# Rework of the kernel's tail: separate residual buffers for the last four token tiles, all eight PSUM banks for the final output projection and FFN, and tail work moved to the scalar engine

A Trainium2 kernel in raw Bass for eight cores, reviewed for correctness before it was run.

## The reference

~~~python
import numpy as np
import jax
import jax.numpy as jnp
def _softmax(x, axis=-1):
    return jax.nn.softmax(x, axis=axis)
def _gelu(x):
    return jax.nn.gelu(x, approximate=True)
def _silu(x):
    return jax.nn.silu(x)
def _sigmoid(x):
    return jax.nn.sigmoid(x)
def _layernorm(x, axis=-1, eps=1e-5):
    m = jnp.mean(x, axis=axis, keepdims=True)
    v = jnp.var(x, axis=axis, keepdims=True)
    return (x - m) / jnp.sqrt(v + eps)
def _scatter_add(tgt, idx, src, axis=0):
    return tgt.at[idx].add(src)
def _segment_sum(src, seg, n):
    return jax.ops.segment_sum(src, seg, n)
kernel_name = 'mk_seq_postln_d1_jaxref_1024_49daa0'
def setup_inputs(seed: int = 0):
    np.random.seed(seed)
    _w = jnp.asarray
    def _L0_attn_setup():
        import jax, jax.numpy as jnp
        import numpy as np
        HEADS = 16
        EPS = 1e-06
        key = jax.random.key(seed)
        k0, k1, k2, k3, k4 = jax.random.split(key, 5)
        b, t, dim = (2, 2048, 1024)
        scale = 0.02
        return {'hidden_states': jax.random.normal(k0, (b, t, dim), dtype=jnp.float32), 'Wq': jax.random.normal(k1, (dim, dim), dtype=jnp.float32) * scale, 'Wk': jax.random.normal(k2, (dim, dim), dtype=jnp.float32) * scale, 'Wv': jax.random.normal(k3, (dim, dim), dtype=jnp.float32) * scale, 'Wo': jax.random.normal(k4, (dim, dim), dtype=jnp.float32) * scale}
    _L0_attn_in = _L0_attn_setup()
    def _L0_ffn_setup():
        import jax, jax.numpy as jnp
        import numpy as np
        B, S, IN, OUT = (4, 8192, 1024, 1024)
        EPS = 1e-06
        def _xla_quantized_matmul(x2d, weight_q, weight_scale):
            amax = jnp.max(jnp.abs(x2d), axis=-1, keepdims=True)
            x_scale = jnp.maximum(amax, EPS) / 127.0
            x_q = jnp.clip(jnp.round(x2d / x_scale), -128, 127).astype(jnp.int8)
            acc = jax.lax.dot_general(x_q, weight_q, (((1,), (1,)), ((), ())), preferred_element_type=jnp.int32)
            return acc.astype(jnp.float32) * x_scale * weight_scale[None, :]
        key = jax.random.key(seed)
        k1, k2, k3, k4 = jax.random.split(key, 4)
        x = jax.random.normal(k1, (B, S, IN), dtype=jnp.float32)
        weight_q = jax.random.randint(k2, (OUT, IN), -128, 128, dtype=jnp.int32).astype(jnp.int8)
        weight_scale = jax.random.uniform(k3, (OUT,), dtype=jnp.float32, minval=0.001, maxval=0.01)
        bias = jax.random.normal(k4, (OUT,), dtype=jnp.float32) * 0.01
        return {'x': x, 'weight_q': weight_q, 'weight_scale': weight_scale, 'bias': bias}
    _L0_ffn_in = _L0_ffn_setup()
    _d = {
        "L0_attn_hidden_states": _L0_attn_in["hidden_states"],
        "L0_attn_Wq": _L0_attn_in["Wq"],
        "L0_attn_Wk": _L0_attn_in["Wk"],
        "L0_attn_Wv": _L0_attn_in["Wv"],
        "L0_attn_Wo": _L0_attn_in["Wo"],
        "L0_ffn_weight_q": _L0_ffn_in["weight_q"],
        "L0_ffn_weight_scale": _L0_ffn_in["weight_scale"],
        "L0_ffn_bias": _L0_ffn_in["bias"],
    }
    _x0 = _d["L0_attn_hidden_states"]
    _d["L0_attn_hidden_states"] = jax.random.normal(jax.random.fold_in(jax.random.key(seed), 1), (8, 2048, 1024), dtype=_x0.dtype)
    del _x0
    return _d
def reference(L0_attn_hidden_states, L0_attn_Wq, L0_attn_Wk, L0_attn_Wv, L0_attn_Wo, L0_ffn_weight_q, L0_ffn_weight_scale, L0_ffn_bias):
    def _L0_attn_ref(hidden_states, Wq, Wk, Wv, Wo):
        import jax, jax.numpy as jnp
        import numpy as np
        HEADS = 16
        EPS = 1e-06
        b, t, dim = hidden_states.shape
        h = HEADS
        d = dim // h
        def proj(W):
            return (hidden_states @ W.T).reshape(b, t, h, d).transpose(0, 2, 1, 3)
        q = proj(Wq) * d ** (-0.5)
        k = proj(Wk)
        v = proj(Wv)
        s = jnp.einsum('bhqd,bhkd->bhqk', q, k)
        attn = 1.0 + s + 0.5 * s * s
        causal = jnp.tril(jnp.ones((t, t), dtype=bool))
        attn = jnp.where(causal, attn, 0.0)
        o = jnp.einsum('bhqk,bhkd->bhqd', attn, v)
        z = jnp.sum(attn, axis=-1, keepdims=True) + EPS
        o = o / z
        y = o.transpose(0, 2, 1, 3).reshape(b, t, dim)
        return y @ Wo.T
    def _L0_ffn_ref(x, weight_q, weight_scale, bias):
        import jax, jax.numpy as jnp
        import numpy as np
        B, S, IN, OUT = (4, 8192, 1024, 1024)
        EPS = 1e-06
        def _xla_quantized_matmul(x2d, weight_q, weight_scale):
            amax = jnp.max(jnp.abs(x2d), axis=-1, keepdims=True)
            x_scale = jnp.maximum(amax, EPS) / 127.0
            x_q = jnp.clip(jnp.round(x2d / x_scale), -128, 127).astype(jnp.int8)
            acc = jax.lax.dot_general(x_q, weight_q, (((1,), (1,)), ((), ())), preferred_element_type=jnp.int32)
            return acc.astype(jnp.float32) * x_scale * weight_scale[None, :]
        orig_shape = x.shape
        x2d = x.reshape(-1, orig_shape[-1])
        out = _xla_quantized_matmul(x2d, weight_q, weight_scale)
        out = out.reshape(*orig_shape[:-1], out.shape[-1])
        out = out + bias
        return out
    x = L0_attn_hidden_states
    x = _layernorm(x + _L0_attn_ref(x, L0_attn_Wq, L0_attn_Wk, L0_attn_Wv, L0_attn_Wo), axis=-1)
    x = _layernorm(x + _L0_ffn_ref(x, L0_ffn_weight_q, L0_ffn_weight_scale, L0_ffn_bias), axis=-1)
    return x
~~~

## The kernel before

This version passed the check below.

~~~python
import contextlib
import numpy as np
import concourse.bass as bass
import concourse.mybir as mybir
from concourse.bass_utils import run_bass_kernel_spmd
F32 = mybir.dt.float32
F16 = mybir.dt.float16
I8 = mybir.dt.int8
AF = mybir.ActivationFunctionType
ALU = mybir.AluOpType
AX = mybir.AxisListType
NCORES = 8
T = 2048
D = 1024
H = 16
NT = T // 128
NCH = D // 128
NP = H // 2
QC = T // 512
RSQRT2 = 0.7071067811865476
QSCALE = 0.125
EPS_Z = 1e-6
EPS_LN = 1e-5
HMAGIC = 1536.0
INV1024 = 1.0 / 1024.0
INV127 = 1.0 / 127.0
NU = 4
LOOK = 3
NB = 6
STEP_US = 0.86
SLOT_US = 0.215
QRING = 8
NX1 = 4
WRING = 7
VB = 130
VROW = NP * VB
SUM_DOWN = 2.0 ** -11
class Sem:
    def __init__(self, handle, name):
        self.h = handle
        self.n = 0
        self.name = name
class Prog:
    ENGINES = ("sync", "gpsimd", "tensor", "scalar", "vector")
    def __init__(self, nc, stack):
        self.nc = nc
        self.stack = stack
        self.q = {e: [] for e in self.ENGINES}
        self.passed = {}
        self.done = {e: self.sem("done_" + e) for e in ("gpsimd", "tensor", "scalar", "vector")}
    def sem(self, name):
        return Sem(self.stack.enter_context(self.nc.semaphore(name)), name)
    def _queue(self, eng, fn, waits, sem, k):
        todo = []
        for tok in waits:
            if tok is None:
                continue
            s, v = tok
            key = (eng, s.name)
            if v <= 0 or self.passed.get(key, 0) >= v:
                continue
            self.passed[key] = v
            todo.append((s, v))
        self.q[eng].append((todo, fn, sem, k))
    def op(self, eng, fn, waits=(), inc=True):
        s = self.done[eng]
        self._queue(eng, fn, waits, s if inc else None, 1)
        if inc:
            s.n += 1
        return (s, s.n)
    def dma(self, eng, fn, sem, waits=()):
        self._queue(eng, fn, waits, sem, 16)
        sem.n += 16
        return (sem, sem.n)
    def emit(self):
        def play(eng, todo):
            for waits, fn, sem, k in todo:
                for s, v in waits:
                    eng.wait_ge(s.h, v)
                inst = fn(eng)
                if sem is not None:
                    inst.then_inc(sem.h, k)
        with self.nc.Block() as block:
            for name in self.ENGINES:
                todo = self.q[name]
                if not todo:
                    continue
                getattr(block, name)(lambda eng, todo=todo: play(eng, todo))
def build_nc():
    nc = bass.Bass("TRN2", target_bir_lowering=False,
                   dynamic_dma_scratch_size=4096)
    d_xtok = nc.dram_tensor("x_tok", [T, D], F32, kind="ExternalInput").ap()
    d_xT = nc.dram_tensor("xT", [QC, 128, NCH * 512], F32, kind="ExternalInput").ap()
    d_wq = nc.dram_tensor("wq", [NP, 128, D], F32, kind="ExternalInput").ap()
    d_wk = nc.dram_tensor("wk", [NP, 128, D], F32, kind="ExternalInput").ap()
    d_wv = nc.dram_tensor("wv", [2, 128, NCH * 512], F32, kind="ExternalInput").ap()
    d_wo = nc.dram_tensor("wo", [2, 128, NCH * 512], F32, kind="ExternalInput").ap()
    d_wf = nc.dram_tensor("wf", [2, 128, NCH * 512], I8, kind="ExternalInput").ap()
    d_wsb = nc.dram_tensor("wsb", [128, D], F32, kind="ExternalInput").ap()
    d_biasb = nc.dram_tensor("biasb", [128, D], F32, kind="ExternalInput").ap()
    d_cst = nc.dram_tensor("cst", [128, 1216], F16, kind="ExternalInput").ap()
    d_out = nc.dram_tensor("out", [T, D], F32, kind="ExternalOutput").ap()
    d_z = nc.dram_tensor("zscr", [NB, 1024], F32, kind="Internal").ap()
    ctx = contextlib.ExitStack()
    P = Prog(nc, ctx)
    place = [4224]
    def sb(name, cols, dt, at=None, parts=128):
        size = cols * {F32: 4, F16: 2, I8: 1}[dt]
        if at is None:
            at = place[0]
            place[0] += (size + 31) // 32 * 32
        return nc.alloc_sbuf_tensor_at(name, [parts, cols], dt, offset=at)
    kT = sb("kT", NP * T, F16)
    vx = sb("vx", NT * VROW, F16)
    qT = sb("qT", QRING * 512, F16)
    slot = [sb(f"slot{i}", NCH * 512, F16) for i in range(3)]
    wr = sb("wr", WRING * D, F16)
    wv = sb("wv_sb", 2 * NCH * 512, F16)
    wo = sb("wo_sb", 2 * NCH * 512, F16)
    wf = sb("wf_sb", 2 * NCH * 512, F16)
    x1 = [sb(f"x1{i}", D, F32) for i in range(NX1)]
    ub = [sb(f"u{i}", 1024, F16) for i in range(NU)]
    osb = [sb(f"osb{i}", 1024, F32) for i in range(2)] + x1
    rzb = [sb(f"rzb{i}", 512, F32) for i in range(2)]
    rzb += [sb(f"rzb{i + 2}", 512, F32, at=place[0] + 2048 * i) for i in range(4)]
    xq = [sb(f"xq{i}", D, F16) for i in range(2)]
    xqT = [sb(f"xqT{i}", D, F16) for i in range(2)]
    wsb = sb("wsb_sb", D, F32)
    biasb = sb("biasb_sb", D, F32)
    bs = [sb(f"bs{i}", VROW, F16) for i in range(2)]
    cst = sb("cst_sb", 1216, F16)
    consts = sb("consts", 8, F32)
    zg = [sb(f"zg{i}", 16, F32, parts=64) for i in range(NB)]
    rz = [sb(f"rz{i}", 16, F32, parts=64) for i in range(NB)]
    stat = sb("stat", 16 * NT, F32)
    junk = sb("junk", D, I8)
    tri2, ident = cst[:, 0:256], cst[:, 256:384]
    sel, fold, step = cst[:, 384:576], cst[:, 576:704], cst[:, 704:1216]
    x_slot = [1, 0, 2, 1]
    o_slot = [1, 0, 2, 0]
    assert place[0] <= nc.sbuf_usable_end, place[0]
    c_rs = consts[:, 0:1]
    c_eps = consts[:, 1:2]
    def st(i):
        return lambda a, b: stat[:, i * NT + a: i * NT + b]
    (S1a, S1b, SQ, MX, MN, M1, V1, MSQ, XS, RQ, S2, MM2, D1, S2a, S2b, SQ2) = [
        st(i) for i in range(16)]
    ps = [ctx.enter_context(nc.psum_tensor(f"ps{i}", [128, 1024], F32)) for i in range(2)]
    oab = ctx.enter_context(nc.psum_tensor("oab", [128, 1024], F32))
    fb = [ctx.enter_context(nc.psum_tensor(f"fb{i}", [128, 512], F32)) for i in range(2)]
    sem_c = {}
    tok_c = {}
    def load_c(name, dst, src):
        sem_c[name] = P.sem("c_" + name)
        tok_c[name] = P.dma("sync", lambda e: e.dma_start(dst[:, :], src), sem_c[name])
    load_c("cst", cst, d_cst)
    P.op("vector", lambda e: e.memset(consts[:, 0:1], RSQRT2), inc=False)
    P.op("vector", lambda e: e.memset(consts[:, 1:2], EPS_LN), inc=False)
    vx_ones = vx[:, :].rearrange("p (b g) -> p b g", g=VB)[:, :, 64:66]
    t_const = P.op("vector", lambda e: e.memset(vx_ones, 1.0))
    tok_x = {}
    def xs(c, fi, a=0, b=512):
        return slot[x_slot[c]][:, fi * 512 + a: fi * 512 + b]
    def load_x(c, pieces, waits=()):
        w = NCH // pieces
        for i in range(pieces):
            s = P.sem(f"x{c}_{i}")
            a, b = i * w * 512, (i + 1) * w * 512
            t = P.dma("gpsimd", lambda e, c=c, a=a, b=b: e.dma_start(
                slot[x_slot[c]][:, a:b], d_xT[c, :, a:b]), s, waits)
            for fi in range(i * w, (i + 1) * w):
                tok_x[(c, fi)] = t
    tok_w = {}
    ring_order = [(c, w, j) for c in range(QC) for w in ("wk", "wq") for j in range(NP)]
    ring_place = {key: i % WRING for i, key in enumerate(ring_order)}
    ring_used = {}
    ring_next = [0]
    sem_ring = [P.sem(f"ring{i}") for i in range(WRING)]
    def load_ring():
        i = ring_next[0]
        if i >= len(ring_order):
            return
        before = None
        if i >= WRING:
            before = ring_used.get(ring_order[i - WRING])
            if before is None:
                return
        ring_next[0] += 1
        c, w, j = ring_order[i]
        src = (d_wk if w == "wk" else d_wq)[j]
        k = i % WRING
        tok_w[ring_order[i]] = P.dma("gpsimd", lambda e: e.dma_start(
            wr[:, k * D:(k + 1) * D], src), sem_ring[k], [before])
    def load_w2(name, dst, src, half, pieces, waits=()):
        w = NCH // pieces
        for i in range(pieces):
            s = P.sem(f"{name}{half}_{i}")
            a, b = i * w * 512, (i + 1) * w * 512
            t = P.dma("gpsimd", lambda e, a=a, b=b: e.dma_start(
                dst[:, half * NCH * 512 + a: half * NCH * 512 + b], src[half, :, a:b]), s, waits)
            for fi in range(i * w, (i + 1) * w):
                tok_w[(name, half, fi)] = t
    load_ring()
    load_x(0, 4)
    for j in range(WRING - 1):
        load_ring()
    bank = {"n": 0, "free": [None, None]}
    def take():
        i = bank["n"] % 2
        bank["n"] += 1
        run_until(lambda: not callable(bank["free"][i]))
        return fb[i], i, bank["free"][i]
    def mm8(out, pairs, waits, box, per=2):
        n = len(pairs)
        for i, (lhs, rhs, w) in enumerate(pairs):
            tok = P.op("tensor", lambda e, lhs=lhs, rhs=rhs, i=i: e.matmul(
                out, lhs, rhs, start=(i == 0), stop=(i == n - 1)),
                list(w) + (list(waits) if i == 0 else []), inc=(i == n - 1))
            if i == n - 1:
                box.append(tok)
            if i % per == per - 1:
                yield per
    evac_q = {}
    evac_k = {}
    evac_v = {}
    t_slast = {}
    t_xdone = {}
    def proj_qk(c, p, which):
        if which == "wq" and c * NP + p >= QRING:
            while t_slast.get(c * NP + p - QRING) is None:
                yield 0
        bk, bi, free = take()
        r = ring_place[(c, which, p)]
        pairs = []
        for fi in range(NCH):
            pairs.append((wr[:, r * D + fi * 128: r * D + (fi + 1) * 128], xs(c, fi),
                          [tok_x[(c, fi)], tok_w[(c, which, p)]]))
        box = []
        yield from mm8(bk[:, :], pairs, [free], box)
        ring_used[(c, which, p)] = box[0]
        t_xdone[c] = box[0]
        load_ring()
        if which == "wk":
            dst = kT[:, p * T + c * 512: p * T + (c + 1) * 512]
            tok = P.op("vector", lambda e: e.tensor_copy(dst, bk[:, :]), [box[0]])
            evac_k[(c, p)] = tok
        else:
            s = (c * NP + p) % QRING
            dst = qT[:, s * 512:(s + 1) * 512]
            tok = P.op("vector", lambda e: e.tensor_scalar(dst, bk[:, :], QSCALE, None, ALU.mult),
                       [box[0], t_slast.get(c * NP + p - QRING)])
            evac_q[(c, p)] = tok
        bank["free"][bi] = tok
    def proj_v(c, tt, half):
        kt = c * 4 + tt
        bk, bi, free = take()
        pairs = []
        for fi in range(NCH):
            pairs.append((xs(c, fi, tt * 128, (tt + 1) * 128),
                          wv[:, (half * NCH + fi) * 512:(half * NCH + fi + 1) * 512],
                          [tok_x[(c, fi)], tok_w[("wv", half, fi)]]))
        box = []
        yield from mm8(bk[:, :], pairs, [free], box)
        t_xdone[c] = box[0]
        base = kt * VROW + half * 4 * VB
        dst = vx[:, base: base + 4 * VB].rearrange("p (q g) -> p q g", g=VB)
        src = bk[:, :].rearrange("p (q a d) -> p q a d", a=2, d=64)
        P.op("vector", lambda e: e.tensor_copy(dst[:, :, 0:64], src[:, :, 0, :]), [box[0]], inc=False)
        tok = P.op("vector", lambda e: e.tensor_copy(dst[:, :, 66:130], src[:, :, 1, :]))
        evac_v[(c, tt, half)] = tok
        bank["free"][bi] = tok
    t_bs = {}
    def block_sums(c):
        for a, b in ((0, 3 * VB), (3 * VB, 6 * VB), (6 * VB, 8 * VB)):
            bk, bi, free = take()
            waits = [free, tok_c["cst"], t_const] + [evac_v[(c, tt, half)] for tt in range(4)
                                                     for half in range(2)]
            for j in range(4):
                kt = 4 * c + j
                tok = P.op("tensor", lambda e, j=j, kt=kt, bk=bk, a=a, b=b: e.matmul(
                    bk[:, 0:b - a], sel[:, 63 - j:191 - j], vx[:, kt * VROW + a: kt * VROW + b],
                    start=(j == 0), stop=(j == 3 and c == 0)), waits, inc=(j == 3 and c == 0))
                waits = []
                if j % 2:
                    yield 2
            if c:
                tok = P.op("tensor", lambda e, bk=bk, a=a, b=b: e.matmul(
                    bk[:, 0:b - a], fold, bs[(c - 1) % 2][:, a:b], start=False, stop=True),
                    [t_bs[c - 1]])
            dst = bs[c % 2]
            t = P.op("vector", lambda e, bk=bk, a=a, b=b: e.tensor_copy(dst[:, a:b], bk[:, 0:b - a]),
                     [tok, t_oconst.get(c - 2)])
            t = P.op("vector", lambda e, bk=bk, a=a, b=b: e.tensor_tensor(
                dst[64:128, a:b], bk[64:128, 0:b - a], dst[64:128, a:b], ALU.subtract), [t])
            bank["free"][bi] = t
        t_bs[c] = t
    t_oconst = {}
    clock = {"now": 0.0, "n": 0}
    later = []
    def at(delay, fn):
        later.append((clock["now"] + delay, clock["n"], fn))
        clock["n"] += 1
        later.sort(key=lambda x: x[:2])
    def run_later():
        while later and later[0][0] <= clock["now"]:
            later.pop(0)[2]()
    def run_until(there):
        while not there():
            clock["now"] = max(clock["now"], later[0][0])
            later.pop(0)[2]()
    t_u = {}
    t_sq = {}
    t_o = {}
    t_s = {}
    t_oev = [None, None]
    t_buf = {}
    t_norm = {}
    sem_zg = [P.sem(f"zg{i}") for i in range(NB)]
    sem_zs = [P.sem(f"zs{i}") for i in range(NB)]
    sem_zb = [P.sem(f"zb{i}") for i in range(NB)]
    sem_mv = [P.sem(f"mv{i}") for i in range(NB)]
    t_ofree = {}
    def u_tiles(c):
        out = [([(kt, 0, 512, 0)], 512, 0) for kt in range(4 * c)]
        out.append(([(4 * c, 0, 512, 0)], 512, 128))
        out.append(([(4 * c + 2, 256, 256, 0)], 256, 128))
        out.append(([(4 * c + 3, 384, 128, 0), (4 * c + 1, 128, 384, 128)], 512, 256))
        return out
    gu = [0]
    def attention(c):
        seq = []
        for p in range(NP):
            tiles = u_tiles(c)
            for i, (subs, cols, diag) in enumerate(tiles):
                seq.append((p, i, len(tiles), subs, cols, diag, gu[0]))
                gu[0] += 1
        def scores(p, i, n, subs, cols, diag, g):
            pt = ps[g % 2]
            s = (c * NP + p) % QRING
            waits = [t_sq.get(g - 2), evac_q[(c, p)]]
            for k, (kt, qo, w, col) in enumerate(subs):
                waits.append(evac_k[(kt // 4, p)])
                for ab in range(2):
                    r = ab * 64
                    last = ab == 1 and k == len(subs) - 1
                    tok = P.op("tensor", lambda e, r=r, kt=kt, qo=qo, w=w, col=col, ab=ab: e.matmul(
                        pt[:, ab * 512 + col: ab * 512 + col + w],
                        kT[r:r + 64, p * T + kt * 128: p * T + (kt + 1) * 128],
                        qT[r:r + 64, s * 512 + qo: s * 512 + qo + w],
                        start=True, stop=True, tile_position=(r, 0)), waits, inc=last)
                    waits = []
            t_s[g] = tok
            if i == n - 1:
                t_slast[c * NP + p] = tok
            u = ub[g % NU]
            src = pt[:, :].rearrange("p (a w) -> p a w", a=2)[:, :, 0:cols]
            dst = u[:, :].rearrange("p (a w) -> p a w", a=2)[:, :, 0:cols]
            tok = P.op("scalar", lambda e: e.activation(dst, src, AF.Square, bias=c_rs, scale=RSQRT2),
                       [t_s[g], t_o.get(g - NU), t_const])
            t_sq[g] = tok
            if diag:
                ud = u[:, :].rearrange("p (a w) -> p a w", a=2)[:, :, 0:diag]
                def mask():
                    t_u[g] = P.op("vector", lambda e: e.scalar_tensor_tensor(
                        ud, ud, 0.5, tri2[:, None, 0:diag].broadcast_to([128, 2, diag]),
                        ALU.add, ALU.mult), [t_sq[g], tok_c["cst"]])
                at(1.0, mask)
            else:
                t_u[g] = tok
        def outputs(p, i, n, subs, cols, diag, g):
            u = ub[g % NU]
            run_until(lambda: g in t_u)
            waits = [t_u[g]]
            if i == 0:
                for ab in range(2):
                    base = p * VB + ab * 2
                    t_oconst[c] = P.op("tensor", lambda e, ab=ab, base=base: e.matmul(
                        oab[:, ab * 512: ab * 512 + 512], bs[c % 2][:, base: base + 128], step,
                        start=True, stop=False), [t_oev[ab], t_bs[c], t_const])
            for k, (kt, qo, w, col) in enumerate(subs):
                for ab in range(2):
                    base = kt * VROW + p * VB + ab * 2
                    last = ab == 1 and k == len(subs) - 1
                    tok = P.op("tensor", lambda e, base=base, qo=qo, w=w, col=col, ab=ab, k=k: e.matmul(
                        oab[:, ab * 512 + qo: ab * 512 + qo + w],
                        vx[:, base: base + 128],
                        u[:, ab * 512 + col: ab * 512 + col + w],
                        start=False, stop=(i == n - 1 and k == len(subs) - 1)),
                        waits + [evac_v[(kt // 4, kt % 4, p // 4)]], inc=last)
                    waits = []
            t_o[g] = tok
            if i == n - 1:
                finish(c * NP + p, p, tok)
        def finish(k, p, tok):
            b = k % (NB if c == 0 else 2)
            before = t_buf.get(b)
            if before:
                run_until(lambda: before[0] in t_norm)
                before = t_norm[before[0]]
            t_buf[b] = (k,)
            t_oev[0] = P.op("scalar", lambda e: e.copy(osb[b][:, 0:512], oab[:, 0:512]),
                            [tok, before])
            t_oev[1] = P.op("vector", lambda e: e.tensor_copy(osb[b][:, 512:1024], oab[:, 512:1024]),
                            [tok, before])
            P.dma("sync", lambda e: e.dma_start(zg[b][0:32, :], osb[b][64:65, 0:512]),
                  sem_zg[b], [t_oev[0], before])
            tz = P.dma("sync", lambda e: e.dma_start(zg[b][32:64, :], osb[b][62:63, 512:1024]),
                       sem_zg[b], [t_oev[1]])
            tm = P.dma("sync", lambda e: e.dma_start(
                osb[b][64:128, 0:512], osb[b][64:128, 512:1024]), sem_mv[b], [tz])
            def invert():
                t = P.op("vector", lambda e: e.tensor_scalar(
                    zg[b][:, :], zg[b][:, :], EPS_Z, None, ALU.add), [tz])
                t = P.op("vector", lambda e: e.reciprocal(rz[b][:, :], zg[b][:, :]), [t])
                ts = P.dma("sync", lambda e: e.dma_start(d_z[b], rz[b][:, :]), sem_zs[b],
                           [t, before])
                P.dma("sync", lambda e: e.dma_start(
                    rzb[b][0:64, :], d_z[b, 0:512][None, :].broadcast_to([64, 512])), sem_zb[b], [ts])
                tb = P.dma("sync", lambda e: e.dma_start(
                    rzb[b][64:128, :], d_z[b, 512:1024][None, :].broadcast_to([64, 512])), sem_zb[b])
                def norm():
                    t_norm[k] = P.op("vector", lambda e: e.tensor_tensor(
                        slot[o_slot[c]][:, p * 512:(p + 1) * 512], osb[b][:, 0:512], rzb[b][:, :],
                        ALU.mult), [tb, tm, t_ofree[c]])
                at(10.0 if c == 0 else 7.0, norm)
            at(10.0 if c == 0 else 5.5, invert)
        for j in range(len(seq) + LOOK):
            if j < len(seq):
                scores(*seq[j])
            if j >= LOOK:
                outputs(*seq[j - LOOK])
            yield 1
    sem_xl = [P.sem(f"xl{i}") for i in range(NX1)]
    sem_ou = [P.sem(f"ou{i}") for i in range(NX1)]
    t_xl = {}
    t_out = {}
    t_x1 = {}
    t_sq1 = {}
    t_chain = {}
    t_xq = {}
    t_xqT = {}
    t_tr = {}
    t_r2 = {}
    t_ff = {}
    t_mm2 = {}
    t_odone = {}
    t_xb = {}
    t_junk = [None]
    quant = [0]
    def load_tile(t):
        b = t % NX1
        t_xl[t] = P.dma("gpsimd", lambda e: e.dma_start(
            x1[b][:, :], d_xtok[t * 128:(t + 1) * 128, :]), sem_xl[b],
            [t_out.get(t - NX1), t_norm[t + 2] if t < NX1 else None])
    def out_proj(t):
        c, tt = t // 4, t % 4
        b = t % NX1
        run_until(lambda: all(c * NP + p in t_norm for p in range(NP)))
        if t not in t_xl:
            load_tile(t)
        for half in range(2):
            bk, bi, free = take()
            pairs = []
            for p in range(NP):
                pairs.append((slot[o_slot[c]][:, p * 512 + tt * 128: p * 512 + (tt + 1) * 128],
                              wo[:, (half * NCH + p) * 512:(half * NCH + p + 1) * 512],
                              [t_norm[c * NP + p], tok_w[("wo", half, p)]]))
            box = []
            yield from mm8(bk[:, :], pairs, [free], box)
            t_odone[c] = box[0]
            acc = (S1a if half == 0 else S1b)(t, t + 1)
            xh = x1[b][:, half * 512:(half + 1) * 512]
            tok = P.op("vector", lambda e, bk=bk, xh=xh, acc=acc: e.scalar_tensor_tensor(
                xh, bk[:, :], 1.0, xh, ALU.mult, ALU.add, accum_out=acc), [box[0], t_xl[t]])
            bank["free"][bi] = tok
        P.op("vector", lambda e: e.reduce_max(MX(t, t + 1), x1[b][:, :], AX.X), [tok], inc=False)
        t_chain[t] = P.op("vector", lambda e: e.tensor_reduce(
            MN(t, t + 1), x1[b][:, :], AX.X, ALU.min))
        def square():
            t_sq1[t] = P.op("scalar", lambda e: e.activation(
                junk[:, :], x1[b][:, :], AF.Square, accum_out=SQ(t, t + 1)), [tok, t_junk[0]])
            t_junk[0] = t_sq1[t]
            if t % 2:
                at(3.5, lambda: chain1(t - 1))
        at(1.2, square)
    def chain1(t0):
        a, b = t0, t0 + 2
        V = lambda fn, w: P.op("vector", fn, w)
        t = V(lambda e: e.tensor_tensor(M1(a, b), S1a(a, b), S1b(a, b), ALU.add), [t_chain[t0 + 1]])
        t = V(lambda e: e.tensor_scalar(M1(a, b), M1(a, b), INV1024, None, ALU.mult), [t])
        t = V(lambda e: e.tensor_tensor(MSQ(a, b), M1(a, b), M1(a, b), ALU.mult), [t])
        t = V(lambda e: e.scalar_tensor_tensor(V1(a, b), SQ(a, b), INV1024, MSQ(a, b),
                                               ALU.mult, ALU.subtract), [t, t_sq1[t0 + 1]])
        tv = t
        t = V(lambda e: e.tensor_tensor(MX(a, b), MX(a, b), M1(a, b), ALU.subtract), [])
        t = V(lambda e: e.tensor_tensor(D1(a, b), M1(a, b), MN(a, b), ALU.subtract), [t])
        t = V(lambda e: e.tensor_tensor(MX(a, b), MX(a, b), D1(a, b), ALU.max), [t])
        def root():
            ts = P.op("scalar", lambda e: e.activation(
                V1(a, b), V1(a, b), AF.Sqrt, bias=c_eps), [tv])
            at(1.8, lambda: scales(ts, t))
        def scales(ts, t):
            t = V(lambda e: e.reciprocal(V1(a, b), V1(a, b)), [ts, t])
            t = V(lambda e: e.tensor_tensor(XS(a, b), MX(a, b), V1(a, b), ALU.mult), [t])
            t = V(lambda e: e.tensor_scalar(XS(a, b), XS(a, b), 1e-6, INV127, ALU.max, ALU.mult), [t])
            t = V(lambda e: e.reciprocal(RQ(a, b), XS(a, b)), [t])
            t = V(lambda e: e.tensor_tensor(S2(a, b), V1(a, b), RQ(a, b), ALU.mult), [t])
            t = V(lambda e: e.tensor_tensor(MM2(a, b), M1(a, b), S2(a, b), ALU.mult), [t])
            t_mm2[t0] = V(lambda e: e.tensor_scalar(
                MM2(a, b), MM2(a, b), -1.0, HMAGIC, ALU.mult, ALU.add), [t])
            quantize()
        at(1.5, root)
    def quantize():
        t0 = quant[0]
        if t0 not in t_mm2 or (t0 > 0 and t0 - 1 not in t_tr):
            return
        quant[0] += 2
        for k in (t0, t0 + 1):
            bf = k % NX1
            t_xq[k] = P.op("vector", lambda e, k=k, bf=bf: e.tensor_scalar(
                xq[k % 2][:, :], x1[bf][:, :], S2(k, k + 1), MM2(k, k + 1), ALU.mult, ALU.add),
                [t_mm2[t0], t_tr.get(k - 2)])
    def turn(t):
        b = t % NX1
        run_until(lambda: t in t_xq)
        bk, bi, free = take()
        pt = bk[:, :].bitcast(F16)
        waits = [free, t_xq[t], tok_c["cst"]]
        for j in range(NCH):
            tok = P.op("tensor", lambda e, j=j: e.transpose(
                pt[:, j * 128:(j + 1) * 128], xq[t % 2][:, j * 128:(j + 1) * 128], ident),
                waits, inc=(j == NCH - 1))
            waits = []
            if j % 4 == 3:
                yield 1
        t_tr[t] = tok
        quantize()
        before = t_ff.get(t - 2)
        def back():
            t_xqT[t] = P.op("scalar", lambda e: e.activation(xqT[t % 2][:, :], pt, AF.Copy, bias=-HMAGIC),
                            [tok, before])
            bank["free"][bi] = t_xqT[t]
        bank["free"][bi] = back
        at(0.5, back)
        t_xb[t] = P.op("vector", lambda e: e.scalar_tensor_tensor(
            x1[b][:, :], x1[b][:, :], V1(t, t + 1), biasb[:, :], ALU.mult, ALU.add),
            [t_xq[t], tok_c["biasb"]])
    def ffn(t):
        b = t % NX1
        run_until(lambda: t in t_xqT)
        te = t_xqT[t]
        for half in range(2):
            bk, bi, free = take()
            pairs = []
            for fi in range(NCH):
                pairs.append((xqT[t % 2][:, fi * 128:(fi + 1) * 128],
                              wf[:, (half * NCH + fi) * 512:(half * NCH + fi + 1) * 512],
                              [te, tok_w[("wf", half, fi)]]))
            box = []
            yield from mm8(bk[:, :], pairs, [free], box)
            t_ff[t] = box[0]
            xh = x1[b][:, half * 512:(half + 1) * 512]
            t1 = P.op("vector", lambda e, bk=bk, half=half: e.scalar_tensor_tensor(
                bk[:, :], bk[:, :], XS(t, t + 1), wsb[:, half * 512:(half + 1) * 512],
                ALU.mult, ALU.mult), [box[0], tok_c["wsb"]])
            acc = (S2a if half == 0 else S2b)(t, t + 1)
            tok = P.op("vector", lambda e, bk=bk, xh=xh, acc=acc: e.scalar_tensor_tensor(
                xh, bk[:, :], 1.0, xh, ALU.mult, ALU.add, accum_out=acc), [t1, t_xb[t]])
            bank["free"][bi] = tok
        t_r2[t] = tok
        def square():
            t_sq1[(t, 2)] = P.op("scalar", lambda e: e.activation(
                junk[:, :], x1[b][:, :], AF.Square, accum_out=SQ2(t, t + 1)), [tok, t_junk[0]])
            t_junk[0] = t_sq1[(t, 2)]
            if t % 2:
                at(2.5, lambda: chain2(t - 1))
        at(1.8, square)
    def chain2(t0):
        a, b = t0, t0 + 2
        V = lambda fn, w: P.op("vector", fn, w)
        t = V(lambda e: e.tensor_tensor(M1(a, b), S2a(a, b), S2b(a, b), ALU.add), [t_r2[t0 + 1]])
        t = V(lambda e: e.tensor_scalar(M1(a, b), M1(a, b), INV1024, None, ALU.mult), [t])
        t = V(lambda e: e.tensor_tensor(MSQ(a, b), M1(a, b), M1(a, b), ALU.mult), [t])
        t = V(lambda e: e.scalar_tensor_tensor(D1(a, b), SQ2(a, b), INV1024, MSQ(a, b),
                                               ALU.mult, ALU.subtract), [t, t_sq1[(t0 + 1, 2)]])
        tv = t
        def root():
            ts = P.op("scalar", lambda e: e.activation(
                D1(a, b), D1(a, b), AF.Sqrt, bias=c_eps), [tv])
            at(1.0, lambda: final(ts))
        def final(ts):
            t = V(lambda e: e.reciprocal(D1(a, b), D1(a, b)), [ts])
            for k in (t0, t0 + 1):
                bf = k % NX1
                tf = P.op("vector", lambda e, k=k, bf=bf: e.tensor_scalar(
                    x1[bf][:, :], x1[bf][:, :], M1(k, k + 1), D1(k, k + 1), ALU.subtract, ALU.mult),
                    [t])
                t_out[k] = P.dma("sync", lambda e, k=k, bf=bf: e.dma_start(
                    d_out[k * 128:(k + 1) * 128, :], x1[bf][:, :]), sem_ou[bf], [tf])
        at(0.9, root)
    def post(c, items):
        for it in items:
            kind, i = it[0], int(it[1])
            t = 4 * c + i
            if kind == "a":
                yield from out_proj(t)
            elif kind == "t":
                yield from turn(t)
            elif kind == "f":
                yield from ffn(t)
    def proj(c, items):
        for it in items:
            kind, i = it[0], int(it[1])
            if kind == "K":
                yield from proj_qk(c, i, "wk")
            elif kind == "Q":
                yield from proj_qk(c, i, "wq")
            elif kind == "V":
                yield from proj_v(c, i % 4, i // 4)
            elif kind == "S":
                yield from block_sums(c)
    def phase(c, order):
        for it in order.split():
            if it[0] == "X":
                load_x(int(it[1]), 2, [t_odone[c - 1] if c else None])
            elif it[0] == "O":
                load_w2("wo", wo, d_wo, int(it[1]), 2)
            elif it[0] == "W":
                load_w2("wf", wf, d_wf, int(it[1]), 1)
            elif it[0] == "T":
                load_tile(4 * c - 4 + int(it[1]))
            elif it[0].isupper():
                yield from proj(min(c + 1, QC - 1), [it])
            else:
                yield from post(c - 1, [it])
    def drive(main, steps, fill, total):
        given = 0.0
        live = True
        for i, _ in enumerate(main):
            clock["now"] += STEP_US
            run_later()
            while live and given < total * (i + 1) / steps:
                w = next(fill, None)
                if w is None:
                    live = False
                elif w == 0:
                    given += 0.01
                    break
                else:
                    given += w
                    clock["now"] += SLOT_US * w
                    run_later()
        drain_fill(fill)
    def drain_fill(fill):
        for w in fill:
            clock["now"] += SLOT_US * w
            run_later()
    for half in range(2):
        load_w2("wv", wv, d_wv, half, 4)
    drain_fill(proj(0, "K0 K1 K2 K3 K4 K5 K6 V0 V1 V2 V3".split()))
    load_x(1, 4)
    drain_fill(proj(0, "V4 V5 V6 V7 S0 K7 Q0 Q1 Q2 Q3 Q4 Q5 Q6 Q7".split()))
    load_c("wsb", wsb, d_wsb)
    load_c("biasb", biasb, d_biasb)
    orders = [
        "K0 K1 X2 K2 K3 K4 K5 O0 K6 K7 V0 V1 V2 V3 O1 V4 V5 V6 V7 S0 Q0 Q1 Q2 Q3 Q4 Q5 Q6 Q7",
        "T0 T1 K0 K1 T2 T3 K2 W0 W1 K3 a0 a1 K4 K5 a2 a3 X3 K6 K7 t0 V0 t1 f0 V1 f1 V2 V3 t2 V4 t3 f2 "
        "V5 f3 V6 V7 S0 Q0 Q1 Q2 Q3 Q4 Q5 Q6 Q7",
        "T0 T1 K0 K1 T2 T3 K2 K3 a0 a1 K4 K5 a2 a3 K6 K7 t0 V0 t1 f0 V1 f1 V2 V3 t2 V4 t3 f2 "
        "V5 f3 V6 V7 S0 Q0 Q1",
        "T0 T1 T2 T3 Q2 Q3 a0 a1 Q4 a2 Q5 a3 Q6 t0 Q7 t1 f0 f1 t2 t3",
    ]
    cost = {"K": 8, "Q": 8, "V": 8, "S": 12, "a": 16, "t": 2, "f": 16}
    t_ofree[0] = t_xdone[0]
    for c in range(QC):
        if c:
            t_ofree[c] = t_xdone[c] if c < QC - 1 else t_odone[1]
        total = sum(cost.get(it[0], 0) for it in orders[c].split())
        drive(attention(c), NP * (4 * c + 3) + LOOK, phase(c, orders[c]), total)
    drain_fill(post(2, ["f2", "f3"]))
    drain_fill(post(3, ["a0", "a1", "a2", "a3", "t0", "t1", "f0", "f1", "t2", "t3", "f2", "f3"]))
    run_until(lambda: not later)
    P.q["sync"].append(([t_out[k] for k in range(NT - NX1, NT)], lambda e: e.nop(), None, 0))
    P.emit()
    ctx.close()
    return nc
_NC_CACHE = None
def kernel(L0_attn_hidden_states, L0_attn_Wq, L0_attn_Wk, L0_attn_Wv,
           L0_attn_Wo, L0_ffn_weight_q, L0_ffn_weight_scale, L0_ffn_bias):
    global _NC_CACHE
    hs = np.asarray(L0_attn_hidden_states, dtype=np.float32)
    assert hs.shape == (NCORES, T, D)
    def by_pairs(w):
        w = np.asarray(w, np.float32).T.reshape(NCH, 128, NP, 128)
        return np.ascontiguousarray(w.transpose(2, 1, 0, 3)).reshape(NP, 128, D)
    def by_halves(w, dt):
        w = np.asarray(w, dt).T.reshape(NCH, 128, 2, 512)
        return np.ascontiguousarray(w.transpose(2, 1, 0, 3)).reshape(2, 128, NCH * 512)
    wsb = np.ascontiguousarray(np.broadcast_to(
        np.asarray(L0_ffn_weight_scale, np.float32)[None, :], (128, D)))
    biasb = np.ascontiguousarray(np.broadcast_to(
        np.asarray(L0_ffn_bias, np.float32)[None, :], (128, D)))
    tri = np.triu(np.ones((128, 128), np.float16))
    tri2 = np.ascontiguousarray(np.concatenate([tri, tri], axis=1))
    identm = np.eye(128, dtype=np.float16)
    sel = np.zeros((128, 192), np.float16)
    sel[:, 64] = SUM_DOWN
    sel[:, 128] = SUM_DOWN
    fold = np.zeros((128, 128), np.float16)
    step = np.zeros((128, 512), np.float16)
    for r in (0, 64):
        fold[r:r + 5, 0] = 1.0
        fold[r:r + 5, 64] = 1.0
        step[r, :] = 0.5 / SUM_DOWN
        for i in range(1, 4):
            step[r + i, 128 * i:] = 0.5 / SUM_DOWN
    cst = np.ascontiguousarray(np.concatenate([tri2, identm, sel, fold, step], axis=1))
    if _NC_CACHE is None:
        _NC_CACHE = build_nc()
    nc = _NC_CACHE
    shared = {
        "wq": by_pairs(L0_attn_Wq), "wk": by_pairs(L0_attn_Wk),
        "wv": by_halves(L0_attn_Wv, np.float32), "wo": by_halves(L0_attn_Wo, np.float32),
        "wf": by_halves(L0_ffn_weight_q, np.int8), "wsb": wsb, "biasb": biasb,
        "cst": cst,
    }
    in_maps = []
    for i in range(NCORES):
        xt = hs[i].T.reshape(NCH, 128, QC, 512).transpose(2, 1, 0, 3)
        in_maps.append({
            "x_tok": np.ascontiguousarray(hs[i]),
            "xT": np.ascontiguousarray(xt).reshape(QC, 128, NCH * 512),
            **shared,
        })
    res = run_bass_kernel_spmd(nc, in_maps, core_ids=list(range(NCORES)))
    out = np.stack([res.results[i]["out"] for i in range(NCORES)], axis=0)
    return out.astype(np.float32)
~~~

## The change

The change shortens the stretch after the last attention chunk. The last four token tiles get their own residual buffers on top of the V weights, which are dead by then, so they load during chunk 3 instead of waiting for earlier outputs to leave. Once attention ends, the score and output PSUM banks join the rotation, and the final output projections start with seven of eight head pairs while the last pair is still being normalised. In the tail, quantisation and the final normalisation run on the scalar engine, and small `tick` steps pace the deferred work.

~~~diff
--- before.py
+++ after.py
@@ -114,12 +114,14 @@
     vx = sb("vx", NT * VROW, F16)
     qT = sb("qT", QRING * 512, F16)
     slot = [sb(f"slot{i}", NCH * 512, F16) for i in range(3)]
     wr = sb("wr", WRING * D, F16)
+    at_wv = place[0]
     wv = sb("wv_sb", 2 * NCH * 512, F16)
     wo = sb("wo_sb", 2 * NCH * 512, F16)
     wf = sb("wf_sb", 2 * NCH * 512, F16)
     x1 = [sb(f"x1{i}", D, F32) for i in range(NX1)]
+    x1_last = [sb(f"x1l{i}", D, F32, at=at_wv + 4096 * i) for i in range(4)]
     ub = [sb(f"u{i}", 1024, F16) for i in range(NU)]
     osb = [sb(f"osb{i}", 1024, F32) for i in range(2)] + x1
     rzb = [sb(f"rzb{i}", 512, F32) for i in range(2)]
     rzb += [sb(f"rzb{i + 2}", 512, F32, at=place[0] + 2048 * i) for i in range(4)]
@@ -203,14 +205,14 @@
     load_ring()
     load_x(0, 4)
     for j in range(WRING - 1):
         load_ring()
-    bank = {"n": 0, "free": [None, None]}
+    bank = {"n": 0, "free": [None, None], "at": [fb[0][:, :], fb[1][:, :]]}
     def take():
-        i = bank["n"] % 2
+        i = bank["n"] % len(bank["at"])
         bank["n"] += 1
         run_until(lambda: not callable(bank["free"][i]))
-        return fb[i], i, bank["free"][i]
+        return bank["at"][i], i, bank["free"][i]
     def mm8(out, pairs, waits, box, per=2):
         n = len(pairs)
         for i, (lhs, rhs, w) in enumerate(pairs):
             tok = P.op("tensor", lambda e, lhs=lhs, rhs=rhs, i=i: e.matmul(
@@ -224,8 +226,9 @@
     evac_k = {}
     evac_v = {}
     t_slast = {}
     t_xdone = {}
+    t_vdone = [None]
     def proj_qk(c, p, which):
         if which == "wq" and c * NP + p >= QRING:
             while t_slast.get(c * NP + p - QRING) is None:
                 yield 0
@@ -235,9 +238,9 @@
         for fi in range(NCH):
             pairs.append((wr[:, r * D + fi * 128: r * D + (fi + 1) * 128], xs(c, fi),
                           [tok_x[(c, fi)], tok_w[(c, which, p)]]))
         box = []
-        yield from mm8(bk[:, :], pairs, [free], box)
+        yield from mm8(bk, pairs, [free], box)
         ring_used[(c, which, p)] = box[0]
         t_xdone[c] = box[0]
         load_ring()
         if which == "wk":
@@ -259,10 +262,11 @@
             pairs.append((xs(c, fi, tt * 128, (tt + 1) * 128),
                           wv[:, (half * NCH + fi) * 512:(half * NCH + fi + 1) * 512],
                           [tok_x[(c, fi)], tok_w[("wv", half, fi)]]))
         box = []
-        yield from mm8(bk[:, :], pairs, [free], box)
+        yield from mm8(bk, pairs, [free], box)
         t_xdone[c] = box[0]
+        t_vdone[0] = box[0]
         base = kt * VROW + half * 4 * VB
         dst = vx[:, base: base + 4 * VB].rearrange("p (q g) -> p q g", g=VB)
         src = bk[:, :].rearrange("p (q a d) -> p q a d", a=2, d=64)
         P.op("vector", lambda e: e.tensor_copy(dst[:, :, 0:64], src[:, :, 0, :]), [box[0]], inc=False)
@@ -294,8 +298,13 @@
                 dst[64:128, a:b], bk[64:128, 0:b - a], dst[64:128, a:b], ALU.subtract), [t])
             bank["free"][bi] = t
         t_bs[c] = t
     t_oconst = {}
+    tail = [False]
+    def tick(us):
+        if tail[0]:
+            clock["now"] += us
+            run_later()
     clock = {"now": 0.0, "n": 0}
     later = []
     def at(delay, fn):
         later.append((clock["now"] + delay, clock["n"], fn))
@@ -429,10 +438,12 @@
                 scores(*seq[j])
             if j >= LOOK:
                 outputs(*seq[j - LOOK])
             yield 1
-    sem_xl = [P.sem(f"xl{i}") for i in range(NX1)]
-    sem_ou = [P.sem(f"ou{i}") for i in range(NX1)]
+    sem_xl = [P.sem(f"xl{i}") for i in range(NX1 + 4)]
+    sem_ou = [P.sem(f"ou{i}") for i in range(NX1 + 4)]
+    def home(t):
+        return (x1[t % NX1], t % NX1) if t < NT - 4 else (x1_last[t - NT + 4], NX1 + t - NT + 4)
     t_xl = {}
     t_out = {}
     t_x1 = {}
     t_sq1 = {}
@@ -447,39 +458,62 @@
     t_xb = {}
     t_junk = [None]
     quant = [0]
     def load_tile(t):
-        b = t % NX1
+        buf, b = home(t)
+        if t < NT - 4:
+            waits = [t_out.get(t - NX1), t_norm[t + 2] if t < NX1 else None]
+        else:
+            waits = [t_vdone[0]]
         t_xl[t] = P.dma("gpsimd", lambda e: e.dma_start(
-            x1[b][:, :], d_xtok[t * 128:(t + 1) * 128, :]), sem_xl[b],
-            [t_out.get(t - NX1), t_norm[t + 2] if t < NX1 else None])
+            buf[:, :], d_xtok[t * 128:(t + 1) * 128, :]), sem_xl[b], waits)
+    begun = {}
+    def out_pairs(t, half, n):
+        c, tt = t // 4, t % 4
+        return [(slot[o_slot[c]][:, p * 512 + tt * 128: p * 512 + (tt + 1) * 128],
+                 wo[:, (half * NCH + p) * 512:(half * NCH + p + 1) * 512],
+                 [t_norm[c * NP + p], tok_w[("wo", half, p)]]) for p in range(n)]
+    def begin_out(t):
+        c = t // 4
+        run_until(lambda: all(c * NP + p in t_norm for p in range(NP - 1)))
+        for half in range(2):
+            bk, bi, free = take()
+            begun[(t, half)] = (bk, bi)
+            for i, (lhs, rhs, w) in enumerate(out_pairs(t, half, NP - 1)):
+                P.op("tensor", lambda e, lhs=lhs, rhs=rhs, i=i, bk=bk: e.matmul(
+                    bk, lhs, rhs, start=(i == 0), stop=False),
+                    w + ([free] if i == 0 else []), inc=False)
+                yield 1
     def out_proj(t):
         c, tt = t // 4, t % 4
-        b = t % NX1
+        buf, _ = home(t)
         run_until(lambda: all(c * NP + p in t_norm for p in range(NP)))
-        if t not in t_xl:
-            load_tile(t)
         for half in range(2):
-            bk, bi, free = take()
-            pairs = []
-            for p in range(NP):
-                pairs.append((slot[o_slot[c]][:, p * 512 + tt * 128: p * 512 + (tt + 1) * 128],
-                              wo[:, (half * NCH + p) * 512:(half * NCH + p + 1) * 512],
-                              [t_norm[c * NP + p], tok_w[("wo", half, p)]]))
-            box = []
-            yield from mm8(bk[:, :], pairs, [free], box)
+            if (t, half) in begun:
+                bk, bi = begun[(t, half)]
+                box = [P.op("tensor", lambda e, bk=bk, half=half: e.matmul(
+                    bk, slot[o_slot[c]][:, (NP - 1) * 512 + tt * 128: (NP - 1) * 512 + (tt + 1) * 128],
+                    wo[:, (half * NCH + NP - 1) * 512:(half * NCH + NP) * 512],
+                    start=False, stop=True), [t_norm[c * NP + NP - 1], tok_w[("wo", half, NP - 1)]])]
+            else:
+                bk, bi, free = take()
+                box = []
+                yield from mm8(bk, out_pairs(t, half, NP), [free], box)
             t_odone[c] = box[0]
             acc = (S1a if half == 0 else S1b)(t, t + 1)
-            xh = x1[b][:, half * 512:(half + 1) * 512]
+            xh = buf[:, half * 512:(half + 1) * 512]
             tok = P.op("vector", lambda e, bk=bk, xh=xh, acc=acc: e.scalar_tensor_tensor(
-                xh, bk[:, :], 1.0, xh, ALU.mult, ALU.add, accum_out=acc), [box[0], t_xl[t]])
+                xh, bk, 1.0, xh, ALU.mult, ALU.add, accum_out=acc), [box[0], t_xl[t]])
             bank["free"][bi] = tok
-        P.op("vector", lambda e: e.reduce_max(MX(t, t + 1), x1[b][:, :], AX.X), [tok], inc=False)
+            tick(0.75)
+        P.op("vector", lambda e: e.reduce_max(MX(t, t + 1), buf[:, :], AX.X), [tok], inc=False)
+        tick(1.2)
         t_chain[t] = P.op("vector", lambda e: e.tensor_reduce(
-            MN(t, t + 1), x1[b][:, :], AX.X, ALU.min))
+            MN(t, t + 1), buf[:, :], AX.X, ALU.min))
+        tick(1.2)
         def square():
             t_sq1[t] = P.op("scalar", lambda e: e.activation(
-                junk[:, :], x1[b][:, :], AF.Square, accum_out=SQ(t, t + 1)), [tok, t_junk[0]])
+                junk[:, :], buf[:, :], AF.Square, accum_out=SQ(t, t + 1)), [tok, t_junk[0]])
             t_junk[0] = t_sq1[t]
             if t % 2:
                 at(3.5, lambda: chain1(t - 1))
         at(1.2, square)
@@ -515,17 +549,22 @@
         if t0 not in t_mm2 or (t0 > 0 and t0 - 1 not in t_tr):
             return
         quant[0] += 2
         for k in (t0, t0 + 1):
-            bf = k % NX1
-            t_xq[k] = P.op("vector", lambda e, k=k, bf=bf: e.tensor_scalar(
-                xq[k % 2][:, :], x1[bf][:, :], S2(k, k + 1), MM2(k, k + 1), ALU.mult, ALU.add),
-                [t_mm2[t0], t_tr.get(k - 2)])
+            buf, _ = home(k)
+            if tail[0]:
+                t_xq[k] = P.op("scalar", lambda e, k=k, buf=buf: e.activation(
+                    xq[k % 2][:, :], buf[:, :], AF.Identity, bias=MM2(k, k + 1), scale=S2(k, k + 1)),
+                    [t_mm2[t0], t_tr.get(k - 2)])
+            else:
+                t_xq[k] = P.op("vector", lambda e, k=k, buf=buf: e.tensor_scalar(
+                    xq[k % 2][:, :], buf[:, :], S2(k, k + 1), MM2(k, k + 1), ALU.mult, ALU.add),
+                    [t_mm2[t0], t_tr.get(k - 2)])
     def turn(t):
-        b = t % NX1
+        buf, _ = home(t)
         run_until(lambda: t in t_xq)
         bk, bi, free = take()
-        pt = bk[:, :].bitcast(F16)
+        pt = bk.bitcast(F16)
         waits = [free, t_xq[t], tok_c["cst"]]
         for j in range(NCH):
             tok = P.op("tensor", lambda e, j=j: e.transpose(
                 pt[:, j * 128:(j + 1) * 128], xq[t % 2][:, j * 128:(j + 1) * 128], ident),
@@ -542,12 +581,13 @@
             bank["free"][bi] = t_xqT[t]
         bank["free"][bi] = back
         at(0.5, back)
         t_xb[t] = P.op("vector", lambda e: e.scalar_tensor_tensor(
-            x1[b][:, :], x1[b][:, :], V1(t, t + 1), biasb[:, :], ALU.mult, ALU.add),
+            buf[:, :], buf[:, :], V1(t, t + 1), biasb[:, :], ALU.mult, ALU.add),
             [t_xq[t], tok_c["biasb"]])
+        tick(1.3)
     def ffn(t):
-        b = t % NX1
+        buf, _ = home(t)
         run_until(lambda: t in t_xqT)
         te = t_xqT[t]
         for half in range(2):
             bk, bi, free = take()
@@ -556,22 +596,23 @@
                 pairs.append((xqT[t % 2][:, fi * 128:(fi + 1) * 128],
                               wf[:, (half * NCH + fi) * 512:(half * NCH + fi + 1) * 512],
                               [te, tok_w[("wf", half, fi)]]))
             box = []
-            yield from mm8(bk[:, :], pairs, [free], box)
+            yield from mm8(bk, pairs, [free], box)
             t_ff[t] = box[0]
-            xh = x1[b][:, half * 512:(half + 1) * 512]
+            xh = buf[:, half * 512:(half + 1) * 512]
             t1 = P.op("vector", lambda e, bk=bk, half=half: e.scalar_tensor_tensor(
-                bk[:, :], bk[:, :], XS(t, t + 1), wsb[:, half * 512:(half + 1) * 512],
+                bk, bk, XS(t, t + 1), wsb[:, half * 512:(half + 1) * 512],
                 ALU.mult, ALU.mult), [box[0], tok_c["wsb"]])
             acc = (S2a if half == 0 else S2b)(t, t + 1)
             tok = P.op("vector", lambda e, bk=bk, xh=xh, acc=acc: e.scalar_tensor_tensor(
-                xh, bk[:, :], 1.0, xh, ALU.mult, ALU.add, accum_out=acc), [t1, t_xb[t]])
+                xh, bk, 1.0, xh, ALU.mult, ALU.add, accum_out=acc), [t1, t_xb[t]])
             bank["free"][bi] = tok
+            tick(1.5)
         t_r2[t] = tok
         def square():
             t_sq1[(t, 2)] = P.op("scalar", lambda e: e.activation(
-                junk[:, :], x1[b][:, :], AF.Square, accum_out=SQ2(t, t + 1)), [tok, t_junk[0]])
+                junk[:, :], buf[:, :], AF.Square, accum_out=SQ2(t, t + 1)), [tok, t_junk[0]])
             t_junk[0] = t_sq1[(t, 2)]
             if t % 2:
                 at(2.5, lambda: chain2(t - 1))
         at(1.8, square)
@@ -589,15 +630,21 @@
                 D1(a, b), D1(a, b), AF.Sqrt, bias=c_eps), [tv])
             at(1.0, lambda: final(ts))
         def final(ts):
             t = V(lambda e: e.reciprocal(D1(a, b), D1(a, b)), [ts])
+            if tail[0]:
+                t = V(lambda e: e.scalar_tensor_tensor(
+                    MSQ(a, b), M1(a, b), -1.0, D1(a, b), ALU.mult, ALU.mult), [t])
             for k in (t0, t0 + 1):
-                bf = k % NX1
-                tf = P.op("vector", lambda e, k=k, bf=bf: e.tensor_scalar(
-                    x1[bf][:, :], x1[bf][:, :], M1(k, k + 1), D1(k, k + 1), ALU.subtract, ALU.mult),
-                    [t])
-                t_out[k] = P.dma("sync", lambda e, k=k, bf=bf: e.dma_start(
-                    d_out[k * 128:(k + 1) * 128, :], x1[bf][:, :]), sem_ou[bf], [tf])
+                buf, bf = home(k)
+                if tail[0]:
+                    tf = P.op("scalar", lambda e, k=k, buf=buf: e.activation(
+                        buf[:, :], buf[:, :], AF.Identity, bias=MSQ(k, k + 1), scale=D1(k, k + 1)), [t])
+                else:
+                    tf = P.op("vector", lambda e, k=k, buf=buf: e.tensor_scalar(
+                        buf[:, :], buf[:, :], M1(k, k + 1), D1(k, k + 1), ALU.subtract, ALU.mult), [t])
+                t_out[k] = P.dma("sync", lambda e, k=k, buf=buf: e.dma_start(
+                    d_out[k * 128:(k + 1) * 128, :], buf[:, :]), sem_ou[bf], [tf])
         at(0.9, root)
     def post(c, items):
         for it in items:
             kind, i = it[0], int(it[1])
@@ -628,8 +675,10 @@
             elif it[0] == "W":
                 load_w2("wf", wf, d_wf, int(it[1]), 1)
             elif it[0] == "T":
                 load_tile(4 * c - 4 + int(it[1]))
+            elif it[0] == "U":
+                load_tile(NT - 4 + int(it[1]))
             elif it[0].isupper():
                 yield from proj(min(c + 1, QC - 1), [it])
             else:
                 yield from post(c - 1, [it])
@@ -667,21 +716,30 @@
         "T0 T1 K0 K1 T2 T3 K2 W0 W1 K3 a0 a1 K4 K5 a2 a3 X3 K6 K7 t0 V0 t1 f0 V1 f1 V2 V3 t2 V4 t3 f2 "
         "V5 f3 V6 V7 S0 Q0 Q1 Q2 Q3 Q4 Q5 Q6 Q7",
         "T0 T1 K0 K1 T2 T3 K2 K3 a0 a1 K4 K5 a2 a3 K6 K7 t0 V0 t1 f0 V1 f1 V2 V3 t2 V4 t3 f2 "
         "V5 f3 V6 V7 S0 Q0 Q1",
-        "T0 T1 T2 T3 Q2 Q3 a0 a1 Q4 a2 Q5 a3 Q6 t0 Q7 t1 f0 f1 t2 t3",
+        "T0 T1 T2 T3 Q2 Q3 a0 a1 Q4 a2 Q5 Q6 a3 Q7 t0 t1 f0 f1 U0 U1 U2 U3 t2 t3 f2 f3",
     ]
     cost = {"K": 8, "Q": 8, "V": 8, "S": 12, "a": 16, "t": 2, "f": 16}
     t_ofree[0] = t_xdone[0]
     for c in range(QC):
         if c:
             t_ofree[c] = t_xdone[c] if c < QC - 1 else t_odone[1]
         total = sum(cost.get(it[0], 0) for it in orders[c].split())
         drive(attention(c), NP * (4 * c + 3) + LOOK, phase(c, orders[c]), total)
-    drain_fill(post(2, ["f2", "f3"]))
-    drain_fill(post(3, ["a0", "a1", "a2", "a3", "t0", "t1", "f0", "f1", "t2", "t3", "f2", "f3"]))
+    bank["at"] = [x[:, a:a + 512] for x in (ps[0], ps[1], oab) for a in (0, 512)] + bank["at"]
+    n = gu[0]
+    bank["free"] = [t_sq[n - 1 if (n - 1) % 2 == 0 else n - 2]] * 2 + \
+        [t_sq[n - 1 if (n - 1) % 2 else n - 2]] * 2 + [t_oev[0], t_oev[1]] + bank["free"]
+    bank["n"] = 0
+    for i in range(4):
+        drain_fill(begin_out(NT - 4 + i))
+    run_until(lambda: QC * NP - 1 in t_norm)
+    tail[0] = True
+    for _ in post(3, ["a0", "a1", "a2", "t0", "t1", "a3", "f0", "f1", "t2", "t3", "f2", "f3"]):
+        pass
     run_until(lambda: not later)
-    P.q["sync"].append(([t_out[k] for k in range(NT - NX1, NT)], lambda e: e.nop(), None, 0))
+    P.q["sync"].append(([t_out[k] for k in range(NT - NX1 - 4, NT)], lambda e: e.nop(), None, 0))
     P.emit()
     ctx.close()
     return nc
 _NC_CACHE = None
~~~

## The check

The check is the build for the chip, then a run in the instruction-level simulator with its race detector on. The run must end, and the outputs must be finite and agree with the reference within bounds. The ways it can end:

A. it passes
B. a data race: two accesses to the same memory (SBUF, PSUM or DRAM) that nothing orders, a PSUM bank conflict among them
C. a semaphore race: a wait that different increments can meet, or an increment or clear that is not ordered with a wait and can change what the wait sees
D. deadlock or hang: instructions wait on each other for ever, whether the build finds the cycle, the simulator stops, or the run times out
E. NaN or inf turns up in an output or on the way
F. wrong values: finite, but they differ from the reference by more than the check allows
G. a read of memory that was never written or still holds another tile's data, or an access out of bounds
H. the build refuses the kernel: no space, an operand or instruction that the hardware rules do not allow, or a check of the builder such as low-precision accumulation
I. the chip stops the program with an error

## The review, before the run

**SBUF overlay.** `x1_last` sits at `at_wv + 4096 * i`. `wv` is 2·8·512 F16, which is 16384 bytes, so four 4096-byte tiles cover it exactly.
- The last readers of `wv` are the chunk 3 `proj_v` matmuls, all issued in phase 2. Phase 3 has no V items.
- The U loads wait on `t_vdone[0]`, the final one of those matmuls. Those matmuls waited on every `wv` DMA, so the old writes are ordered as well.
- `home(t)` gives tiles 12–15 semaphores 4–7, each used once. The closing nop waits for `t_out[8..15]`, which covers both sets. By hand count the kernel has about 80 semaphores.

**Removed lazy load.** `if t not in t_xl` is gone. Phases 1–3 issue T0–T3 before a0, and phase 3 issues U0–U3, so all 16 tiles have a `t_xl`.

**PSUM rotation.** `ps0`, `ps1` and `oab` give six banks and `fb` gives two, eight in total.
- The `ps` banks are freed by the last even and last odd `t_sq`, and each parity expression picks the right one of n-1 and n-2. The `oab` halves are freed by `t_oev[0]` and `t_oev[1]`.
- A pending `back` holding an old bank index would corrupt the renumbered list. However, f2 and f3 now end phase 3, and each runs `run_until(lambda: t in t_xqT)`, so no callable remains.
- `begin_out` takes banks 0–7 for tiles 12–15. Then t0 and t1 take 0 and 1 (freed by a0), f0 takes 2 and 3 (a1), and f1 takes 4 and 5 (a2). t2 and t3 take 6 and 7 (a3), f2 takes 0 and 1 (freed by `back`), and f3 takes 2 and 3 (f0).
- No bank is taken again while its projection is open. Each bank holds one accumulation group, with `start` only on its first matmul, so no other group clears its written bits.
- The eighth matmul waits on `t_norm[31]` and carries the increment that vector waits for.

**Scalar quantise.** It waits on `t_mm2[t0]`, a later vector token than the writes of the residual, S2 and MM2. It also waits on `t_tr.get(k - 2)` for `xq`. The in-place vector `t_xb` waits on `t_xq[t]`, now a scalar token, so the write-after-read is closed. The result lies near 1536 in F16, where the spacing is 1, so rounding to an integer still happens on output.

**Scalar final.** `MSQ = (M1·-1)·D1`, then `D1·x + MSQ`, equals `(x-M1)·D1`. The activation waits on the MSQ token, which follows the reciprocal. MSQ's earlier reader precedes the sqrt round trip. The output DMA waits on `tf`. Bias and scale are `[128,1]` F32, which the ScalarE page ("ScalarE: Activation LUTs") allows for both.

**xqT reuse.** `before = t_ff.get(t - 2)`: tiles 10 and 11 finish FFN in phase 3. f0 and f1 precede t2 and t3.

**Phase 3 order.** The total is 184 over 123 steps, about 1.5 units per step. Q2 ends near step 5, Q3 near 11, Q4 near 37, Q5 near 53, Q6 near 59 and Q7 near 75. They are needed at 30, 45, 60, 75, 90 and 105, so no `evac_q` key is missing. The chunk 2 `t_slast` values all exist.

**Deadlock.** Every wait names a token already queued, so program order is a valid schedule. `tick` may insert deferred operations between the halves of an operation, but those closures use no bank being held and do not re-enter `tick`. Each `run_until` has its event pending.

**Closures.** The new loop lambdas bind `bk`, `half`, `k` and `buf`. `c` and `tt` are constant in their frame.

**Least trusted.** `bk.bitcast(F16)` is now applied to half of a 1024-column PSUM tensor, at offset 512 for t1, instead of a whole tensor. 1024 F16 columns still fill one 2 KiB bank, and a general access-pattern bitcast handles the offset. The builder could object.

A 91%, B 3%, C 1%, D 1%, E 0.5%, F 1.5%, G 0.5%, H 1%, I 0.5%.

Forecast: A

## The result

The version passed the check. It also gave the right result on a Trainium2 chip.

## Why

**The V weights are dead before they are overwritten.** `x1_last` starts at `at_wv + 4096 * i`. The `wv` tensor is 2·8·512 F16 values, 16384 bytes, so four tiles of 4096 bytes fill it exactly.

The last V items stand in the third order string, and the fourth has none. The U loads come from the fourth and wait on `t_vdone[0]`, set in `proj_v` after each group. Tensor runs in order, so the last such token covers all earlier readers of `wv`. No new wait is emitted for it: before the last ring load the gpsimd queue already waited on chunk 3's Q0, a later tensor token than V7's, so `_queue` drops this one.

**Each bank is handed over after its last reader.** The rotation grows to eight: two halves each of `ps[0]`, `ps[1]` and `oab`, then the two `fb` banks. The `ps` entries start with the last even and last odd `t_sq`, the scalar reads of the scores. The `oab` entries start with `t_oev[0]` and `t_oev[1]`.

`begin_out` runs for four tiles with two halves each, so it takes indices 0 to 7 in order. The count is then 8, and the later takes go as follows:
- t0 and t1 take 0 and 1, freed by a0.
- f0 takes 2 and 3, freed by a1; f1 takes 4 and 5, freed by a2.
- t2 and t3 take 6 and 7, freed by a3.
- f2 takes 0 and 1, freed by `back`; f3 takes 2 and 3, freed by f0.

In the list `"a0", "a1", "a2", "t0", "t1", "a3", "f0", ...`, each projection precedes the item that reuses its banks. If f1 stood before a2, `take()` would return index 4 with its old free token. The FFN matmuls would then write into an open projection group. That order was not run.

**No deferred callback carries an old bank number.** `back` stores its token through `bank["free"][bi]`. Renumbering the list while one was pending would credit the wrong bank. The fourth order string now ends in `t2 t3 f2 f3`, and `ffn` begins with `run_until(lambda: t in t_xqT)`, so both callbacks have run before the list is rebuilt.

**The split accumulation is one group per bank.** The first seven matmuls use `start=(i == 0), stop=False`; the eighth uses `start=False, stop=True`, waits on `t_norm[c * NP + NP - 1]` and carries the increment. A `start` on the eighth would have dropped seven head pairs from the sum.

**Moving work to scalar adds cross-engine edges, and they are there.** Quantisation waits on `t_mm2[t0]`, the vector token of the last write to `MM2`, which follows the writes to the residual and `S2`. The in-place vector op of `turn` waits on `t_xq[t]`, now a scalar token. The final activation waits on the token of the `MSQ` write, which follows the reciprocal.

**The numbers stay the same in meaning.** `D1*x + (-M1*D1)` equals `(x-M1)*D1`. The quantised value lies within about 127 of 1536, where F16 has spacing 1, so the write to `xq` still rounds to an integer. Scalar may round differently from vector's multiply and add in a rare near-tie; the check accepted the result.

**What is not settled.** No run with a part left out is shown, so the pass shows that the whole holds, not that each wait was needed. The time saved is not shown.

## On a chip

A simulator pass leaves open the real overlap of tensor, scalar and vector on the eight rotating PSUM banks; the Trainium skill's PSUM page says that two engines in one bank and quadrant at once raise an error and mostly give wrong data, where a safe schedule has to come from semaphores. The reported chip run gave the right result, which supports the bank hand-over; how many runs that covers is not shown.

## The review in hindsight

The forecast of A was right. The deciding step was the written-out bank sequence, from "`begin_out` takes banks 0–7 for tiles 12–15" to "No bank is taken again while its projection is open". Together with the check that no callable survives the renumbering, it closed the riskiest part of the change.

The least trusted place, `bk.bitcast(F16)` on half of a wider PSUM tensor, did not trouble the build. That was a fair place to leave doubt, since no line of the kernel before showed the form.

Two small gaps remain. The review did not note that `tick(1.2)` can put other vector work between `reduce_max`, queued with `inc=False`, and the `tensor_reduce` whose token covers it; in-order completion on vector keeps this right. It also did not say that `final` reads `tail[0]` when it is called. Here the 56 steps of `begin_out` move the build's clock by about 12 µs, past the 6.2 µs of delays from f3 to `final`, so tiles 10 and 11 still take the vector branch; either branch computes the same expression.

## What to carry to other kernels

When a change enlarges a rotating set of banks, write out the index each take receives and the last event that freed it, and check that no pending callback holds an index from the old numbering. When an accumulation group is left open across other work, check that the item that closes it comes before the item that reuses its bank. When an operation moves to another engine, look again at every write-after-read on its operands.
